# A change to a kernel

A Trainium2 kernel in raw Bass. Each change is traced through the code before it is run; then its result is given, and at the end why.

## The inputs

The reference program's inputs, by name, type and shape:

~~~text
x: float32 [4, 512, 512]
ctx_512: float32 [4, 512, 128]
L0_xattn_q_norm_w: float32 [512]
L0_xattn_k_norm_w: float32 [128]
L0_xattn_w_out: float32 [512, 512]
L0_ffn_W_router: float32 [512, 8]
L0_ffn_W_gate: float32 [512, 1376]
L0_ffn_W_up: float32 [512, 1376]
L0_ffn_W_down: float32 [1376, 512]
L0_ffn_sA_gate: float32 [512, 8]
L0_ffn_sB_gate: float32 [8, 1376]
L0_ffn_sA_up: float32 [512, 8]
L0_ffn_sB_up: float32 [8, 1376]
L0_ffn_sA_down: float32 [1376, 8]
L0_ffn_sB_down: float32 [8, 512]
L0_ffn_A_gate: float32 [8, 512, 8]
L0_ffn_B_gate: float32 [8, 8, 1376]
L0_ffn_A_up: float32 [8, 512, 8]
L0_ffn_B_up: float32 [8, 8, 1376]
L0_ffn_A_down: float32 [8, 1376, 8]
L0_ffn_B_down: float32 [8, 8, 512]
L0_ffn_expert_bias: float32 [8]
L1_xattn_W_k: float32 [128, 128]
L1_xattn_b_k: float32 [128]
L1_xattn_ln_gamma: float32 [512]
L1_xattn_ln_beta: float32 [512]
L1_ffn_router_w: float32 [64, 512]
L1_ffn_w_gate: float32 [64, 512, 192]
L1_ffn_w_up: float32 [64, 512, 192]
L1_ffn_w_down: float32 [64, 192, 512]
~~~

## The kernel

This version passes the check below. Parts that the changes do not touch are left out, as marked.

~~~python
import concourse.bass as bass
from concourse import mybir
F32 = mybir.dt.float32
F32R = mybir.dt.float32r
BF16 = mybir.dt.bfloat16
U32 = mybir.dt.uint32
ALU = mybir.AluOpType
ACT = mybir.ActivationFunctionType
AX = mybir.AxisListType.X
P = 128
B, T, C = 4, 512, 512
NT = T // P
KC = C // P
H, G = 16, 4
HPG = H // G
HD = C // H
CKV = G * HD
ROT = HD // 2
# ... lines 19 to 23 left out
WBG = KC * 2 * P
# ... lines 25 to 27 left out
E1, K1, F1, CAP = 64, 8, 192, 128
# ... lines 29 to 34 left out
class Chain:
# ... lines 36 to 41 left out
    def post(self, instruction):
        self.n += 1
        instruction.then_inc(self.sem, 1)
        return self.n
    def need(self, n):
        self.engine.wait_ge(self.sem, self.base + n)
    def end(self):
        assert self.n == self.per, (self.sem, self.n, self.per)
def build(nc, x, ctx_in, w, out, hx):
# ... lines 51 to 55 left out
        size = -(-size * mybir.dt.size(dt) // 32) * 32
        t = nc.alloc_sbuf_tensor_at(name, shape, dt, offset=place["at"])
        place["at"] += size
        assert place["at"] <= 229344, (name, place["at"])
        return t
    def sem(name):
        return nc.alloc_semaphore(name)
    PS = nc.alloc_psum_tensor("PS", [P, 8 * 512], F32)
    def bank(i, a=0, b=512, parts=P):
        return PS[0:parts, i * 512 + a:i * 512 + b]
    projected = PS[:, 2 * 512:4 * 512].rearrange("p (t c) -> p t c", t=NT)[:, :, 0:PJ]
    ident = sb("ident", [P, P])
    identb = sb("identb", [P, P], BF16)
    mask_qk = sb("mask_qk", [P, P], BF16)
    mask_kq = sb("mask_kq", [P, P], BF16)
    zrow = sb("zrow", [1, 512], BF16)
    dummy = sb("dummy", [P, 1])
    revt = sb("revt", [E1, T])
    KEYS = [sb(f"KEYS{i}", [E1, CAP + T]) for i in range(2)]
    LST = sb("LST", [E1, CAP])
    next8 = sb("next8", [E1, 8])
    mhalf = sb("mhalf", [P, 8])
    IDX = sb("IDX", [P, E1], U32)
    part3_base = place["at"]
    blockmask = sb("blockmask", [P, NT, P])
    sel = sb("sel", [P, HPG, P], F32R)
    cosw = sb("cosw", [P, NT, C])
    sinw = sb("sinw", [P, NT, C])
    cosk = sb("cosk", [P, NT, CKV])
    sink = sb("sink", [P, NT, CKV])
    woH = sb("woH", [P, KC, C], F32R)
    woL = sb("woL", [P, KC, C], F32R)
    acH = sb("acH", [P, KC, PJ], F32R)
    acL = sb("acL", [P, KC, PJ], F32R)
    bdH = sb("bdH", [LR, C], F32R)
    bdL = sb("bdL", [LR, C], F32R)
    wk = sb("wk", [CKV, CKV])
    bk_col = sb("bk_col", [P, 1])
    gam = sb("gam", [P, T])
    bet = sb("bet", [P, T])
    ebias = sb("ebias", [P, E0])
    rw = sb("rw", [P, KC, E1])
    X = sb("X", [P, NT, C])
    XIN = sb("XIN", [P, NT, C])
    CTX = sb("CTX", [P, NT, CKV])
    KVT = sb("KVT", [P, T])
    KV = sb("KV", [P, NT, CKV])
    V8 = sb("V8", [P, NT, HPG * (P + HD)])
    ST6 = sb("ST6", [P, NT, 6])
    MV = sb("MV", [P, NT, 2])
    sm = [sb(f"sm{i}", [P, NT]) for i in range(6)]
    XN = sb("XN", [P, NT, C])
    QR = sb("QR", [P, NT, C])
    KR = sb("KR", [P, NT, CKV])
    FST6 = sb("FST6", [P, 2 * NT, 6])
    FMV = sb("FMV", [P, 2 * NT, 2])
# ... lines 112 to 117 stand in the diff
    Y = sb("Y", [P, NT, T])
    HN = sb("HN", [P, NT, HROW])
    KS = sb("KS", [P, NT, P])
    QS = [sb(f"QS{n}", [P, NT, P]) for n in range(HPG)]
    KST = sb("KST", [P, T], F32R)
    QST = [sb(f"QST{n}", [P, T], F32R) for n in range(HPG)]
    NM = sb("NM", [P, NT * HPG])
    NM2 = sb("NM2", [P, P])
    RM = sb("RM", [P, T], F32R)
    SUMS = sb("SUMS", [P, T])
    UN = sb("UN", [P, T])
    RD = sb("RD", [P, NT * HPG])
    RDB = sb("RDB", [P, NT * HPG, HD])
    PT = sb("PT", [P, 10, P * HPG])
    OT = sb("OT", [P, G, T])
    pt_at = [0, 4, 7, 9]
    def PTj(j):
        return PT[:, pt_at[j]:pt_at[j] + NT - j, :].rearrange("p a b -> p (a b)").rearrange(
            "p (n q) -> p n q", n=HPG)
    place["at"] = region
    XTH = sb("XTH", [P, KC, T], F32R)
    XTL = sb("XTL", [P, KC, T], F32R)
    WRAW = [sb(f"WRAW{s}", [P, WCOLS]) for s in range(2)]
    WHI = [sb(f"WHI{s}", [P, WCOLS], F32R) for s in range(2)]
    WLO = [sb(f"WLO{s}", [P, WCOLS], F32R) for s in range(2)]
    SIL = sb("SIL", [P, T])
    HID = sb("HID", [P, T])
    HH = [sb(f"HH{s}", [P, T], F32R) for s in range(2)]
    HL = [sb(f"HL{s}", [P, T], F32R) for s in range(2)]
    LG = sb("LG", [P, NT, 2, LR])
    LXH = sb("LXH", [LR, 2, T], F32R)
    LXL = sb("LXL", [LR, 2, T], F32R)
    LDH = sb("LDH", [LR, T], F32R)
    LDL = sb("LDL", [LR, T], F32R)
    r8 = [sb(f"r8_{i}", [P, NT, E0]) for i in range(4)]
    top2 = sb("top2", [P, NT, 8])
    WX = sb("WX", [P, NT, LR])
    WXT = sb("WXT", [LR, T])
    LD = sb("LD", [LR, T])
    place["at"] = region
    XTF = sb("XTF", [P, KC, T])
    OT1 = sb("OT1", [P, T])
    SC = sb("SC", [P, NT, E1])
    SR = sb("SR", [P, NT, E1])
    MK = sb("MK", [P, NT, E1])
    t8 = sb("t8", [P, NT, 8])
    nmx = sb("nmx", [P, NT])
    ssum = sb("ssum", [P, NT])
    assert place["at"] <= region + 2 * KC * T * 4
    place["at"] = region
    wq_bc = sb("wq_bc", [P, C])
    wkn_bc = sb("wkn_bc", [P, CKV])
    cq = sb("cq", [P, NT, HD])
    sq = sb("sq", [P, NT, HD])
    ck = sb("ck", [P, NT, HD])
    sk = sb("sk", [P, NT, HD])
# ... lines 174 to 184 left out
    def row(g):
        return slice(g, g + 1) if isinstance(g, int) else bass.ds(g, 1)
# ... lines 187 to 190 left out
    names = ("x_loaded ctx_loaded rev_loaded f_in f_out f_dve alone_dve alone_pool alone_pe alone_sp "
             "qab_ready q_ready k_ready norm_in norm_out ctxT_ps ctxT_sb kvT_ps kv_ps kv_act kv_row "
# ... lines 193 to 201 left out
    S = {n: sem(n) for n in names}
# ... lines 203 to 213 left out
    def rotary_table(engine, kind, t):
# ... lines 215 to 217 left out
        def table(ap, a, b):
            return ap[:, t, a:b].unsqueeze(1).broadcast_to([P, nh, b - a])
        yield engine.tensor_tensor(heads(tab_c[:, t, :], 0, HD), heads(wt[:, :], 0, HD), table(c_, 0, HD), ALU.mult)
        yield engine.tensor_tensor(heads(tab_s[:, t, :], 0, ROT), heads(wt[:, :], ROT, HD), table(s_, 0, ROT), ALU.mult)
        yield engine.tensor_tensor(heads(tab_s[:, t, :], ROT, HD), heads(wt[:, :], 0, ROT), table(s_, ROT, HD), ALU.mult)
    def alone(engine, name):
        engine.sem_inc(S["alone_" + name], 1)
    def list_round(dve, n, c):
        step = Chain(dve, S["list_dve"], 6, n * 6)
        for h in range(2):
            src, dst = KEYS[h], KEYS[1 - h]
# ... lines 229 to 232 left out
            step(dve.tensor_copy(LST[:, bass.ds(16 * c + 8 * h, 8)], next8[:, :]))
# ... lines 234 to 240 left out
    with nc.Block() as block:
        @block.sync
        def _(sp):
            def load_batch(b):
                ctx_rows, x_rows = ((ap[b * T:(b + 1) * T, :] if isinstance(b, int) else ap[bass.ds(b * T, T), :])
                                    for ap in (ctx_in, x))
                sp.dma_start(CTX[:, :, :], rows(ctx_rows, NT)).then_inc(S["ctx_loaded"], 16)
                sp.dma_start(XIN[:, :, :], rows(x_rows, NT)).then_inc(S["x_loaded"], 16)
            load_batch(0)
            for dst, src in ((cq, w["cos_q"]), (sq, w["sin_q"]), (ck, w["cos_k"]), (sk, w["sin_k"])):
                sp.dma_start(dst[:, :, :], src).then_inc(tables_loaded, 16)
            for dst, src, n in ((wq_bc, w["wq"], C), (wkn_bc, w["wkn"], CKV)):
                sp.dma_start(dst[:, :], bcast(src, n)).then_inc(tables_loaded, 16)
            for dst, src in CONSTANTS:
                sp.dma_start(dst[(slice(None),) * len(src.shape)], src).then_inc(setup_loaded, 16)
            sp.dma_start(bk_col[:, :], w["bk"].rearrange("(p a) -> p a", a=1)).then_inc(setup_loaded, 16)
            for dst, src, n in ((gam, w["gamma"], T), (bet, w["beta"], T), (ebias, w["ebias"], E0)):
                sp.dma_start(dst[:, :], bcast(src, n)).then_inc(setup_loaded, 16)
            sp.wait_ge(setup_dve, 1)
            sp.dma_start(hx[NTOK:ROWS, :], ZR[:, :]).then_inc(S["hx_stored"], 16)
            sp.dma_start(out[NTOK:ROWS, :], ZR[:, 0:C]).then_inc(S["out_stored"], 16)
            with sp.Fori(0, B) as b:
                sp.wait_ge(S["v_ready"], 1 + G * (b + 1))
                alone(sp, "sp")
                sp.wait_ge(S["x1_ready"], 1 + NT * (b + 1))
                alone(sp, "sp")
                sp.dma_start(WRAW[0][:, :], w["ffn"][0:P, :]).then_inc(w_loaded[0], 16)
                sp.dma_start(WRAW[1][:, :], w["ffn"][P:2 * P, :]).then_inc(w_loaded[1], 16)
                load_batch(b + 1)
                sp.dma_start(revt[:, :], w["revt"][:, bass.ds(b * T, T)]).then_inc(S["rev_loaded"], 16)
                def load_w(f, slot):
                    sp.wait_ge(S["wg_hi"], 1 + b * NF + f - 1)
                    sp.wait_ge(S["wg_lo"], 1 + b * NF + f - 1)
                    sp.wait_ge(S["wd_hi"], 1 + b * NF + f - 1)
                    sp.wait_ge(S["wd_lo"], 1 + b * NF + f - 1)
                    alone(sp, "sp")
                    sp.dma_start(WRAW[slot][:, :], w["ffn"][bass.ds(f * P, P), :]).then_inc(w_loaded[slot], 16)
                with sp.Fori(1, NF // 2) as i:
                    load_w(2 * i, 0)
                    load_w(2 * i + 1, 1)
                load_w(NF - 1, 0)
                sp.wait_ge(S["key_ready"], 1 + b + 1)
                alone(sp, "sp")
                sp.dma_start(rows(hx[bass.ds(b * T, T), :], NT), HN[:, :, :]).then_inc(S["hx_stored"], 16)
                sp.dma_start(rows(out[bass.ds(b * T, T), :], NT), X[:, :, :]).then_inc(S["out_stored"], 16)
            sp.wait_ge(S["hx_stored"], 16 * (B + 1))
            sp.wait_ge(S["out_stored"], 16 * (B + 1))
        @block.gpsimd
        def _(pool):
            for name in S:
                if name not in BY_DMA:
                    pool.sem_inc(S[name], 1)
            for name in M:
                pool.sem_inc(M[name], 1)
            def front_power(fb, n):
                pool.wait_ge(S["f_in"], 1 + 2 * fb + n)
                if n == 1:
                    ins = pool.tensor_tensor(finv[:, :], fvar[:, :], mhalf[:, :], ALU.pow)
# ... lines 299 to 309 stand in the diff
                pool.wait_ge(S["stack_T"], 1 + 5 * gi)
                kin = KR[:, :, cols(g, HD)].unsqueeze(2).broadcast_to([P, NT, 2, HD])
                ks = KS[:, :, :].rearrange("p t (r s d) -> p t r s d", r=2, s=2)
                alone(pool, "pool")
                gstep(pool.tensor_copy(ks[:, :, :, 0, :].bitcast(F32R), kin))
                alone(pool, "pool")
                pool.tensor_tensor(ks[:, :, :, 1, :], kin, ks[:, :, :, 0, :], ALU.subtract).then_inc(S["stack_ready"], 1)
                for n in range(HPG):
                    qin = QR[:, :, cols(g, P, n * HD, HD)].unsqueeze(2).broadcast_to([P, NT, 2, HD])
                    qs = QS[n][:, :, :].rearrange("p t (s r d) -> p t s r d", r=2, s=2)
                    gstep(pool.tensor_copy(qs[:, :, 0, :, :].bitcast(F32R), qin))
                    alone(pool, "pool")
                    pool.tensor_tensor(qs[:, :, 1, :, :], qin, qs[:, :, 0, :, :], ALU.subtract).then_inc(S["stack_ready"], 1)
                gstep.end()
            def values(gi, g):
                pool.wait_ge(S["pv_ps"], 1 + gi)
                alone(pool, "pool")
                diagonal = V8[:, :, :].rearrange("p t (n c) -> p t n c", c=P + HD)[:, :, :, 0:HD]
                pool.tensor_copy(diagonal, CTX[:, :, cols(g, HD)].unsqueeze(2).broadcast_to(
                    [P, NT, HPG, HD])).then_inc(S["v_ready"], 1)
            def first_group(fb):
                pool.wait_ge(S["q_ready"], 1 + NT * (fb + 1))
                pool.wait_ge(S["k_ready"], 1 + fb + 1)
                stacks(fb * G, 0)
                values(fb * G, 0)
            front_power(0, 1)
            front_power(0, 2)
            pool.wait_ge(tables_loaded, 16 * 6)
            for t in range(NT - POOL_TABLES, NT):
# ... lines 339 to 345 stand in the diff
                    pool.wait_ge(S["norm_in"], 1 + 4 * b + n)
                    pool.tensor_tensor(sm[1][:, :], sm[0][:, :], mhalf[:, 0:NT], ALU.pow).then_inc(S["norm_out"], 1)
                def split_output(gi, g):
                    pool.wait_ge(S["o_ready"], 1 + gi + 1)
                    alone(pool, "pool")
                    pool.tensor_copy(OTH[:, row(g), :], OT[:, row(g), :]).then_inc(S["oT_hi"], 1)
                    pool.wait_ge(S["oT_hi"], 1 + (G - 1) * b + g + 1)
                    alone(pool, "pool")
                    pool.tensor_tensor(OTL[:, row(g), :], OT[:, row(g), :], OTH[:, row(g), :],
                                       ALU.subtract).then_inc(S["oT_lo"], 1)
                stacks(b * G + 1, 1)
                alone(pool, "pool")
                with pool.Fori(0, G - 2) as g:
                    stacks(b * G + g + 2, g + 2)
                    values(b * G + g + 1, g + 1)
                    split_output(b * G + g, g)
                values(b * G + G - 1, G - 1)
                split_output(b * G + G - 2, G - 2)
                pool.wait_ge(S["oT_lo"], 1 + (G - 1) * (b + 1))
                power(1)
                def hidden(f, slot):
                    pool.wait_ge(S["hid_ready"], 1 + b * NF + f + 1)
                    pool.wait_ge(S["dn_ps"], 1 + b * NF + f - 1)
                    hid_split(slot)
                def hid_split(slot):
                    alone(pool, "pool")
                    pool.tensor_copy(HH[slot][:, :], HID[:, :]).then_inc(S["hh_ready"], 1)
                def hidden_tail(f, slot):
                    pool.wait_ge(S["hh_ready"], 1 + b * NF + f + 1)
                    pool.tensor_tensor(HL[slot][:, :], HID[:, :], HH[slot][:, :], ALU.subtract).then_inc(S["hl_ready"], 1)
                pool.wait_ge(S["hid_ready"], 1 + b * NF + 1)
                pool.wait_ge(S["dn_ps"], 1 + b * NF)
                hid_split(0)
                hidden_tail(0, 0)
                front_power(b + 1, 1)
                def two_chunks(i):
                    for d in (1, 2):
                        hidden(2 * i + d, d % 2)
                        hidden_tail(2 * i + d, d % 2)
                        if d == 1 and isinstance(i, int):
                            front_power(b + 1, 2)
                    front_q(b + 1, i)
                two_chunks(0)
                alone(pool, "pool")
                with pool.Fori(1, NF // 2 - 1) as i:
                    two_chunks(i)
                for f in (NF - 2, NF - 1):
                    hidden(f, f % 2)
                    hidden_tail(f, f % 2)
                power(2)
                first_group(b + 1)
                power(3)
                power(4)
                pool.wait_ge(S["norm_out"], 1 + 4 * (b + 1))
        @block.scalar
        def _(act):
# ... lines 402 to 405 left out
            def first_group(fb):
                act.wait_ge(S["ctxT_ps"], 1 + fb + 1)
                act.activation(XN[:, 3, :], bank(5), ACT.Copy).then_inc(S["ctxT_sb"], 1)
                for item, bk in FIRST_STACKS:
                    if item == 3:
                        act.wait_ge(S["kvT_ps"], 1 + fb + 1)
                        act.activation(KVT[:, :], bank(5), ACT.Identity, bias=bk_col[:, 0:1]).then_inc(S["kv_act"], 1)
                    act.wait_ge(S["stack_T"], 1 + 5 * G * fb + item + 1)
                    act.activation(([KST] + QST)[item][:, :], bank(bk), ACT.Copy).then_inc(S["stack_sb_a"], 1)
                act.wait_ge(S["kv_ps"], 1 + fb + 1)
# ... lines 416 to 487 left out
                                   ACT.Copy).then_inc(S["xT3_sb"], 1)
                act.wait_ge(S["o1_ps"], 1 + b + 1)
                act.activation(OT1[:, :], bank(4), ACT.Copy, scale=float(C) ** -0.5).then_inc(S["o1_sb"], 1)
                first_group(b + 1)
                for t in range(NT):
                    act.wait_ge(S["y_ready"], 1 + NT * b + t + 1)
                    act.activation(Y[:, t, :], Y[:, t, :], ACT.Exp, bias=nmx[:, t:t + 1],
                                   accum_out=ssum[:, t:t + 1]).then_inc(S["e_ready"], 1)
                for t in range(NT):
                    act.wait_ge(S["xT4_ps"], 1 + NT * b + t + 1)
                    act.activation(XTF[:, :, t * P:(t + 1) * P], bank(4 + t).rearrange("p (k q) -> p k q", k=KC),
                                   ACT.Copy).then_inc(S["xT4_sb"], 1)
                act.wait_ge(S["lgt_max"], 1 + b + 1)
                act.activation(SC[:, :, :], SC[:, :, :], ACT.Exp).then_inc(S["lgt_exp"], 1)
                act.wait_ge(S["lgt_exp"], 1 + b + 1)
        @block.vector
        def _(dve):
            step = Chain(dve, S["dve_step"], DVE_B)
            gstep = Chain(dve, S["g_dve"], DVE_G)
            fstep = Chain(dve, S["f_dve"], KSTEPS["f_dve"])
            def sig(instruction, name, value):
                instruction.then_inc(S[name], 1)
                dve.wait_ge(S[name], 1 + value)
            def front_norms(fb):
                fstep.base, fstep.n = fb * KSTEPS["f_dve"], 0
                dve.wait_ge(S["ctx_loaded"], 16 * (fb + 1))
                dve.wait_ge(S["x_loaded"], 16 * (fb + 1))
                alone(dve, "dve")
                for i in range(2 * NT):
                    ins = dve.bn_stats(FST6[:, i, :], CTX[:, i, :] if i < NT else XIN[:, i - NT, :])
                    if i < 2 * NT - 1:
                        ins.then_inc(S["f_dve"], 1)
                        fstep.n += 1
                    else:
                        fstep(ins)
                for i in range(2 * NT):
                    alone(dve, "dve")
                    ins = dve.bn_aggr(FMV[:, i, :], FST6[:, i, :])
                    if i < 2 * NT - 1:
                        ins.then_inc(S["f_dve"], 1)
                        fstep.n += 1
                    else:
                        fstep(ins)
                fstep(dve.tensor_tensor(fscale[:, :], FMV[:, 0:NT, 0], FMV[:, 0:NT, 0], ALU.mult))
                fstep(dve.tensor_tensor(fscale[:, :], fscale[:, :], FMV[:, 0:NT, 1], ALU.add))
                fstep(dve.tensor_scalar(fvar[:, 0:NT], fscale[:, :], EPS_RMS, None, ALU.add))
                sig(dve.tensor_scalar(fvar[:, NT:2 * NT], FMV[:, NT:2 * NT, 1], EPS_LN, None, ALU.add),
                    "f_in", 2 * fb + 1)
            def front_scales(fb):
                dve.wait_ge(S["f_out"], 1 + 2 * fb + 1)
                fstep(dve.tensor_tensor(fscale[:, :], finv[:, NT:2 * NT], finv[:, NT:2 * NT], ALU.mult))
                fstep(dve.tensor_tensor(fscale[:, :], fscale[:, :], FMV[:, NT:2 * NT, 1], ALU.mult))
                sig(dve.tensor_scalar(fvar2[:, :], fscale[:, :], EPS_RMS, None, ALU.add), "f_in", 2 * fb + 2)
                dve.wait_ge(S["f_out"], 1 + 2 * fb + 2)
                fstep(dve.tensor_tensor(fscale[:, :], finv[:, NT:2 * NT], fms[:, :], ALU.mult))
            def rotary(xm, qa, qb, tab_c, tab_s, last):
                hv = lambda ap, a, z: ap.rearrange("p (h d) -> p h d", d=HD)[:, :, a:z]
# ... lines 545 to 562 stand in the diff
                rotary(XW, QA, QB, flat(cosk[:, :, :]), flat(sink[:, :, :]), fstep)
                sig(dve.tensor_tensor(flat(KR[:, :, :]), QA, QB, ALU.add), "k_ready", fb + 1)
            setup = Chain(dve, setup_dve, None)
# ... lines 566 to 587 stand in the diff
            dve.wait_ge(setup_act, 4)
            setup(dve.tensor_tensor(woL[:, :, :], wo_raw[:, :, :], woH[:, :, :], ALU.subtract))
            setup(dve.tensor_tensor(acL[:, :, :], ac_raw[:, :, :], acH[:, :, :], ALU.subtract))
            setup(dve.tensor_tensor(bdL[:, :], bd_raw[:, :], bdH[:, :], ALU.subtract))
            with dve.Fori(0, B) as b:
                step.base, step.n = b * DVE_B, 0
                norms = [0]
                def inverse_root():
                    dve.wait_ge(S["norm_out"], 1 + 4 * b + norms[0])
                def stats(tile, make, name):
                    for t in range(NT + 1):
                        if t < NT:
                            make(t)
                        if t > 0:
                            dve.wait_ge(S[name], 1 + NT * b + t)
                            n = step.post(dve.bn_stats(ST6[:, t - 1, :], tile(t - 1)))
                    step.need(n)
                    alone(dve, "dve")
                    for t in range(NT):
                        n = step.post(dve.bn_aggr(MV[:, t, :], ST6[:, t, :]))
                    step.need(n)
                def variances(eps):
                    norms[0] += 1
                    sig(dve.tensor_scalar(sm[0][:, :], MV[:, :, 1], eps, None, ALU.add), "norm_in", 4 * b + norms[0])
                def layer_norm(make, name, dst, ready):
                    stats(lambda t: X[:, t, :], make, name)
                    variances(EPS_LN)
                    inverse_root()
                    for t in range(NT):
                        dve.tensor_scalar(dst[:, t, 0:C], X[:, t, :], MV[:, t, 0:1], sm[1][:, t:t + 1],
                                          ALU.subtract, ALU.mult).then_inc(S[ready], 1)
                    dve.wait_ge(S[ready], 1 + NT * (b + 1))
                step(dve.memset(NM2[:, :], 0.0))
                alone(dve, "dve")
                def maxima(gi):
                    for i, (t, n0, nh, at, width) in enumerate(MAX_UNITS):
                        dve.wait_ge(S["s_ps"], 1 + MU * gi + i + 1)
                        src = PS[:, at:at + nh * width].rearrange("p (n k) -> p n k", n=nh)[:, :, 0:(t + 1) * P]
                        dve.tensor_reduce(NM[:, t * HPG + n0:t * HPG + n0 + nh], src, AX, ALU.max,
                                          negate=True).then_inc(S["s_max"], 1)
                    dve.wait_ge(S["s_max"], 1 + MU * (gi + 1))
                    dve.wait_ge(S["mt_ps"], 1 + gi)
                    gstep(dve.tensor_copy(NM2[:, 0:16].bitcast(F32R), NM[:, :]))
                    sig(dve.tensor_tensor(NM2[:, 32:48], NM[:, :], NM2[:, 0:16], ALU.subtract), "nm_ready", gi + 1)
                    dve.wait_ge(S["mt_ps"], 1 + gi + 1)
                    sig(dve.tensor_tensor(RM[:, :].rearrange("p (t q) -> p t q", t=NT),
                                          bank(3, 0, P).unsqueeze(1).broadcast_to([P, NT, P]), blockmask[:, :, :],
                                          ALU.mult), "rm_ready", gi + 1)
                def normalise(gi, g):
                    dve.wait_ge(S["sums_T"], 1 + gi + 1)
                    dve.wait_ge(S["inv_ps"], 1 + gi)
                    ones = bank(0).rearrange("p (t n d) -> p t n d", t=NT, n=HPG)
                    gstep(dve.reciprocal(RD[:, :].rearrange("p (t n) -> p t n", t=NT), ones[:, :, :, 0]))
                    sig(dve.tensor_copy(RDB[:, :, :], RD[:, :].unsqueeze(2).broadcast_to([P, NT * HPG, HD])),
                        "sums_inv", gi + 1)
                    dve.wait_ge(S["oT_lo"], 1 + (G - 1) * b)
# ... lines 644 to 646 left out
                    sig(dve.tensor_tensor(OT[:, row(g), :], bank(1).unsqueeze(1), UN[:, :].unsqueeze(1), ALU.mult),
# ... lines 648 to 651 left out
                with dve.Fori(0, G - 1) as g:
# ... lines 653 to 655 left out
                    for i, (item, bk, dst) in enumerate(((2, 2, QST[1]), (4, 5, QST[3]))):
                        dve.wait_ge(S["stack_T"], 1 + 5 * (gi + 1) + item + 1)
                        sig(dve.tensor_copy(dst[:, :], bank(bk)), "stack_sb_d", DVE_STACKS * b + 2 * g + i + 1)
# ... lines 659 to 664 left out
                sig(dve.tensor_tensor(OTL[:, G - 1, :], OT[:, G - 1, :], OTH[:, G - 1, :], ALU.subtract),
                    "oT_last_lo", b + 1)
                dve.wait_ge(S["out_stored"], 16 * (b + 1))
                def x1(t):
                    dve.wait_ge(S["op_ps"], 1 + NT * b + t + 1)
                    dve.tensor_tensor(X[:, t, :], bank(2 + t), XIN[:, t, :], ALU.add).then_inc(S["x1_ready"], 1)
                layer_norm(x1, "x1_ready", XN, "xn_ready")
                for t in range(NT):
                    dve.wait_ge(S["xT_hi"], 1 + NT * b + t + 1)
                    sl = slice(t * P, (t + 1) * P)
                    sig(dve.tensor_tensor(XTL[:, :, sl], bank(4 + t).rearrange("p (k q) -> p k q", k=KC),
                                          XTH[:, :, sl], ALU.subtract), "xT_lo", NT * b + t + 1)
                def w_rest(n, slot, a, z, hi, lo):
                    dve.wait_ge(S[hi], 1 + b * NF + n + 1)
                    sig(dve.tensor_tensor(WLO[slot][:, a:z], WRAW[slot][:, a:z], WHI[slot][:, a:z], ALU.subtract),
                        lo, b * NF + n + 1)
                w_rest(0, 0, 0, WD, "wg_hi", "wg_lo")
                n = step.post(dve.memset(WX[:, :, 0:R0], 1.0 / R0))
                dve.wait_ge(S["sig_ready"], 1 + b + 1)
                step(dve.tensor_scalar(r8[1][:, :, :], r8[0][:, :, :], 1.0, None, ALU.add))
                step(dve.reciprocal(r8[0][:, :, :], r8[1][:, :, :]))
                step(dve.tensor_tensor(r8[1][:, :, :], r8[0][:, :, :],
                                       ebias[:, :].unsqueeze(1).broadcast_to([P, NT, E0]), ALU.add))
                alone(dve, "dve")
                for t in range(NT):
                    n = step.post(dve.max(top2[:, t, :], r8[1][:, t, :]))
                step.need(n)
                step(dve.memset(top2[:, :, 2:8], ABSENT))
                alone(dve, "dve")
                for t in range(NT):
                    n = step.post(dve.match_replace(r8[2][:, t, :], top2[:, t, :], r8[1][:, t, :], ABSENT))
                step.need(n)
                step(dve.tensor_tensor(r8[3][:, :, :], r8[2][:, :, :], r8[1][:, :, :], ALU.not_equal))
                step(dve.tensor_tensor(r8[2][:, :, :], r8[3][:, :, :], r8[0][:, :, :], ALU.mult))
                step(dve.tensor_reduce(sm[2][:, :], r8[2][:, :, :], AX, ALU.add))
                step(dve.tensor_scalar(sm[3][:, :], sm[2][:, :], 1e-8, float(R0), ALU.add, ALU.mult))
                step(dve.reciprocal(sm[2][:, :], sm[3][:, :]))
                step(dve.tensor_tensor(r8[3][:, :, :], r8[2][:, :, :],
                                       sm[2][:, :].unsqueeze(2).broadcast_to([P, NT, E0]), ALU.mult))
                step(dve.tensor_copy(WX[:, :, R0:LR].rearrange("p t (e r) -> p t e r", e=E0),
                                     r8[3][:, :, :].unsqueeze(3).broadcast_to([P, NT, E0, R0])))
                sig(dve.tensor_tensor(LG[:, :, :, :], projected[:, :, E0:PJ].rearrange("p t (h r) -> p t h r", h=2),
                                      WX[:, :, :].unsqueeze(2).broadcast_to([P, NT, 2, LR]), ALU.mult),
                    "lg_ready", b + 1)
                def chunk(f, slot, last=False, meanwhile=lambda: None):
                    if not last:
                        w_rest(f + 1, 1 - slot, 0, WD, "wg_hi", "wg_lo")
                    w_rest(f, slot, WD, WCOLS, "wd_hi", "wd_lo")
                    meanwhile()
                    dve.wait_ge(S["sil_ready"], 1 + b * NF + f + 1)
                    dve.wait_ge(S["up_ps"], 1 + b * NF + f + 1)
                    dve.wait_ge(S["hl_ready"], 1 + b * NF + f)
                    sig(dve.tensor_tensor(HID[:, :], SIL[:, :], bank(1), ALU.mult), "hid_ready", b * NF + f + 1)
                for h in range(2):
                    dve.wait_ge(S["lx_hi"], 1 + 2 * b + h + 1)
                    sig(dve.tensor_tensor(LXL[:, h, :], bank(6 + h, parts=LR), LXH[:, h, :], ALU.subtract),
                        "lx_lo", 2 * b + h + 1)
                step(dve.tensor_copy(KEYS[0][:, 0:CAP], LST[:, :]))
                chunk(0, 0)
                front_norms(b + 1)
                fdone = KSTEPS["f_dve"] - 3 * NT - 4
                def two_chunks(i):
                    for d in (1, 2):
                        chunk(2 * i + d, d % 2)
                        if d == 1 and isinstance(i, int):
                            front_scales(b + 1)
# ... lines 731 to 736 stand in the diff
                with dve.Fori(1, NF // 2 - 1) as i:
# ... lines 738 to 743 stand in the diff
                dve.wait_ge(S["ha_ps"], 1 + b + 1)
                dve.wait_ge(S["wxT_sb"], 1 + b + 1)
                sig(dve.tensor_tensor(LD[:, :], bank(2, parts=LR), WXT[:, :], ALU.mult), "ld_ready", b + 1)
                dve.wait_ge(S["ld_hi"], 1 + b + 1)
                sig(dve.tensor_tensor(LDL[:, :], LD[:, :], LDH[:, :], ALU.subtract), "ld_lo", b + 1)
                def x2(t):
                    dve.wait_ge(S["ffn_ps"], 1 + NT * b + t + 1)
                    dve.tensor_tensor(X[:, t, :], bank(4 + t), X[:, t, :], ALU.add).then_inc(S["x2_ready"], 1)
                layer_norm(x2, "x2_ready", XN, "xn3_ready")
                stats(bank, lambda t: None, "sim_ps")
                variances(EPS_SIM)
                scaled, shifted, peaks = [0] * NT, [0] * NT, 0
                for t in range(NT):
                    scaled[t] = step.post(dve.scalar_tensor_tensor(
                        out=Y[:, t, :], in0=bank(t), scalar=MV[:, t, 0:1], in1=gam[:, :],
                        op0=ALU.subtract, op1=ALU.mult))
                inverse_root()
                for t in range(NT + 1):
                    if t < NT:
                        step.need(scaled[t])
                        shifted[t] = step.post(dve.scalar_tensor_tensor(
                            out=Y[:, t, :], in0=Y[:, t, :], scalar=sm[1][:, t:t + 1], in1=bet[:, :],
                            op0=ALU.mult, op1=ALU.add))
                    if t > 0:
                        step.need(shifted[t - 1])
                        dve.tensor_reduce(nmx[:, t - 1:t], Y[:, t - 1, :], AX, ALU.max,
                                          negate=True).then_inc(S["y_ready"], 1)
                dve.wait_ge(S["e_ready"], 1 + NT * (b + 1))
                step(dve.reciprocal(sm[2][:, :], ssum[:, :]))
                def x3(t):
                    dve.scalar_tensor_tensor(out=X[:, t, :], in0=Y[:, t, :], scalar=sm[2][:, t:t + 1],
                                             in1=X[:, t, :], op0=ALU.mult, op1=ALU.add).then_inc(S["x3_ready"], 1)
                dve.wait_ge(S["hx_stored"], 16 * (b + 1))
                layer_norm(x3, "x3_ready", HN, "xn4_ready")
                dve.wait_ge(S["lgt_ps"], 1 + b + 1)
                lg = bank(4, 0, NT * E1).rearrange("p (t e) -> p t e", t=NT)
                step(dve.tensor_reduce(sm[2][:, :], lg, AX, ALU.max))
                sig(dve.tensor_tensor(SC[:, :, :], lg, sm[2][:, :].unsqueeze(2).broadcast_to([P, NT, E1]),
                                      ALU.subtract), "lgt_max", b + 1)
                dve.wait_ge(S["lgt_exp"], 1 + b + 1)
                step(dve.tensor_reduce(sm[2][:, :], SC[:, :, :], AX, ALU.add))
                step(dve.reciprocal(sm[3][:, :], sm[2][:, :]))
                step(dve.tensor_tensor(SC[:, :, :], SC[:, :, :], sm[3][:, :].unsqueeze(2).broadcast_to([P, NT, E1]),
                                       ALU.mult))
                alone(dve, "dve")
                for t in range(NT):
                    n = step.post(dve.max(t8[:, t, :], SC[:, t, :]))
                step.need(n)
                alone(dve, "dve")
                for t in range(NT):
                    n = step.post(dve.match_replace(SR[:, t, :], t8[:, t, :], SC[:, t, :], -1.0))
                step.need(n)
                sig(dve.tensor_scalar(MK[:, :, :], SR[:, :, :], 0.0, None, ALU.is_lt), "mk_ready", b + 1)
                step(dve.tensor_tensor(SR[:, :, :], MK[:, :, :], SC[:, :, :], ALU.mult))
                step(dve.tensor_reduce(sm[2][:, :], SR[:, :, :], AX, ALU.add))
                step(dve.tensor_scalar(sm[3][:, :], sm[2][:, :], 1e-20, None, ALU.add))
                step(dve.reciprocal(sm[2][:, :], sm[3][:, :]))
                step(dve.tensor_tensor(HN[:, :, C:HROW], SR[:, :, :],
                                       sm[2][:, :].unsqueeze(2).broadcast_to([P, NT, E1]), ALU.mult))
                dve.wait_ge(S["rev_loaded"], 16 * (b + 1))
                dve.wait_ge(S["mk_ps"], 1 + b + 1)
                sig(dve.tensor_tensor(KEYS[0][:, CAP:CAP + T], bank(5, parts=E1), revt[:, :],
# ... lines 806 to 808 left out
        def _(pe):
# ... lines 810 to 819 left out
            def masks(at, nh, width, c, mask):
                per = min(nh, 512 // width)
                for n in range(0, nh, per):
                    blocks = PS[:, at + n * width:at + (n + per) * width].rearrange("p (n k) -> p n k", n=per)
                    pe.matmul(blocks[:, :, c:c + P], identb[:, :], mask[:, :].unsqueeze(1).broadcast_to(
# ... lines 825 to 836 left out
            def first_group(fb, o1_read):
                pe.wait_ge(S["ctx_loaded"], 16 * (fb + 1))
# ... lines 839 to 843 left out
                stack_T(fb * G, FIRST_STACKS[0:3])
                pe.wait_ge(S["ctxT_sb"], 1 + fb + 1)
                ctxT = XN[:, 3, :]
                pe.matmul(bank(5), wk[:, :], ctxT, start=True, stop=True).then_inc(S["kvT_ps"], 1)
                for i in (3, 4):
                    pe.wait_ge(S["stack_sb_a"], 1 + ACT_STACKS * fb + i - 2)
                    stack_T(fb * G, FIRST_STACKS[i:i + 1])
                pe.wait_ge(S["stack_sb_a"], 1 + ACT_STACKS * fb + 3)
                pe.wait_ge(S["kv_act"], 1 + fb + 1)
# ... lines 853 to 862 left out
            with pe.Fori(0, B) as b:
# ... lines 864 to 879 left out
                def times_v(gi, *units):
                    for u in units:
# ... lines 882 to 888 left out
                        for n in range(n0, n0 + nh):
                            mm = pe.matmul(bank(6 + n // 2, j * P, T), V8[:, j, n * P:(n + 1) * P], PTj(j)[:, n, :],
# ... lines 891 to 980 left out
                for t in range(NT):
                    pe.wait_ge(S["xn_ready"], 1 + NT * b + t + 1)
                    for k in range(KC):
                        mm = pe.transpose(bank(4 + t, k * P, (k + 1) * P), XN[:, t, k * P:(k + 1) * P], ident[:, :])
# ... lines 985 to 993 left out
                def gate_up(f, slot, parts="weights lora"):
                    hi, lo = WHI[slot], WLO[slot]
                    pe.wait_ge(S["wg_lo"], 1 + b * NF + f + 1)
                    for h, (bk, free, done) in enumerate(((0, "sil_ready", "gate_ps"), (1, "hid_ready", "up_ps"))):
                        if "weights" in parts:
                            pe.wait_ge(S[free], 1 + b * NF + f)
                            for k in range(KC):
                                c0 = k * 2 * P + h * P
                                three(bank(bk), (hi[:, c0:c0 + P], lo[:, c0:c0 + P]), (XTH[:, k, :], XTL[:, k, :]),
                                      k == 0, False)
                        if "lora" in parts:
                            c0 = WBG + h * P
                            three(bank(bk), (hi[0:LR, c0:c0 + P], lo[0:LR, c0:c0 + P]), (LXH[:, h, :], LXL[:, h, :]),
# ... lines 1007 to 1052 left out
                for t in range(NT):
                    pe.wait_ge(S["xn3_ready"], 1 + NT * b + t + 1)
                    for k in range(KC):
                        mm = pe.transpose(bank(t, k * P, (k + 1) * P), XN[:, t, k * P:(k + 1) * P], ident[:, :])
# ... lines 1057 to 1114 left out
    with nc.Block() as block:
# ... lines 1116 to 1132 left out
        def _(pool):
# ... lines 1134 to 1141 left out
            def scatter(e, s, first=False):
# ... lines 1143 to 1148 left out
                pool.indirect_dma_start(out=out, out_offset=bass.IndirectOffsetOnAxis(ap=IDX1[s][:, 0:1], axis=0),
                                        in_=YE[s % 4][:, :], in_offset=None, compute_op=ALU.add,
# ... lines 1151 to 1167 left out
        def _(pe):
# ... lines 1169 to 1198 left out
            pe.transpose(bank(0, 0, E1), LST[:, :], ident[0:E1, 0:E1]).then_inc(lst_ps, 1)
# ... lines 1200 to 1241 left out
        def _(dve):
            dve.tensor_copy(KEYS[0][:, 0:CAP], LST[:, :]).then_inc(lst_ready, 1)
            dve.wait_ge(lst_ready, 1)
            done = 6 * B * (NF // 2 - 1) * 2
            step = Chain(dve, S["list_dve"], 2 * CAP // 8, done)
            for c in range(CAP // 8):
                src, dst, group = KEYS[c % 2], KEYS[1 - c % 2], LST[:, 8 * c:8 * c + 8]
# ... lines 1249 to 1254 left out
            step = Chain(dve, S["list_dve"], 4, done + 2 * CAP // 8)
            lt = bank(0, 0, E1)
            step(dve.tensor_scalar(lv[:, :], lt, 0.0, None, ALU.is_gt))
            step(dve.tensor_scalar(LT[:, :], lt, -1.0, float(2 * NTOK), ALU.mult, ALU.add))
            step(dve.tensor_scalar(LT[:, :], LT[:, :], dummy[:, 0:1], None, ALU.subtract))
            step(dve.tensor_tensor(LT[:, :], LT[:, :], lv[:, :], ALU.mult))
            dve.tensor_scalar(IDX[:, :], LT[:, :], dummy[:, 0:1], None, ALU.add).then_inc(idx_ready, 1)
# ... lines 1262 to 1285 left out
def shape_constants():
# ... lines 1287 to 1303 left out
    inv = (np.float32(1.0) / np.float32(10000.0) ** (np.arange(0, HD, 2, dtype=np.float32) / np.float32(HD)))
# ... lines 1305 to 1307 left out
    sin = sin * np.where(np.arange(HD) < ROT, -1.0, 1.0)
    tiled = lambda a: np.ascontiguousarray(a.astype(np.float32).reshape(NT, P, HD).transpose(1, 0, 2))
    scale = float(HD) ** -0.5
# ... lines 1311 to 1361 left out
~~~

## The check

Each version is built for the chip and then run in the instruction-level simulator with its race detector on. The run must end, and the outputs must be finite and agree with the reference within bounds. A version can fail by a data race, a semaphore race, a deadlock, NaN or inf, wrong values, a read of memory that it has not written, or a refusal by the build. The simulator fills memory that was never written with NaN and refuses most reads of bytes that still belong to an earlier tile.

## Change 1, to the kernel above

~~~diff
--- before.py
+++ after.py
@@ -112,6 +112,7 @@
     fvar, finv = sb("fvar", [P, 2 * NT]), sb("finv", [P, 2 * NT])
     fvar2, fscale, fms = sb("fvar2", [P, NT]), sb("fscale", [P, NT]), sb("fms", [P, NT])
     XW, QA, QB = XN[:, 0, :], XN[:, 1, :], XN[:, 2, :]
+    FIRST_QAB = ((QA, QB), (XN[:, 3, :], X[:, 0, :]))
     region = place["at"]
     OTH = sb("OTH", [P, KC, T], F32R)
     OTL = sb("OTL", [P, KC, T], F32R)
@@ -299,11 +300,11 @@
                 else:
                     ins = pool.tensor_tensor(fms[:, :], fvar2[:, :], mhalf[:, 0:NT], ALU.pow)
                 ins.then_inc(S["f_out"], 1)
-            def front_q(fb, t):
+            def front_q(fb, t, qab=(QA, QB)):
                 pool.wait_ge(S["qab_ready"], 1 + NT * fb + t + 1)
                 if not isinstance(t, int):
                     alone(pool, "pool")
-                pool.tensor_tensor(QR[:, row(t), :], QA.unsqueeze(1), QB.unsqueeze(1), ALU.add).then_inc(S["q_ready"], 1)
+                pool.tensor_tensor(QR[:, row(t), :], qab[0].unsqueeze(1), qab[1].unsqueeze(1), ALU.add).then_inc(S["q_ready"], 1)
             gstep = Chain(pool, S["g_pool"], POOL_G)
             def stacks(gi, g):
                 gstep.base, gstep.n = gi * POOL_G, 0
@@ -339,7 +340,7 @@
                 for operation in rotary_table(pool, "q", t):
                     operation.then_inc(tables_made, 1)
             for t in range(NT):
-                front_q(0, t)
+                front_q(0, t, FIRST_QAB[t % len(FIRST_QAB)])
             first_group(0)
             with pool.Fori(0, B) as b:
                 def power(n):
@@ -545,18 +546,16 @@
                 fstep(dve.tensor_tensor(qa, xm, tab_c, ALU.mult))
                 fstep(dve.tensor_tensor(hv(qb, 0, ROT), hv(xm, ROT, HD), hv(tab_s, 0, ROT), ALU.mult))
                 last(dve.tensor_tensor(hv(qb, ROT, HD), hv(xm, 0, ROT), hv(tab_s, ROT, HD), ALU.mult))
-            def front_q(fb, t):
+            def front_q(fb, t, qab=(QA, QB)):
                 if isinstance(t, int):
                     xt, sc, mn, tc, ts = XIN[:, t, :], fscale[:, t:t + 1], FMV[:, NT + t, 0:1], cosw[:, t, :], sinw[:, t, :]
                 else:
                     xt, sc, mn = (XIN[:, bass.ds(t, 1), :].rearrange("p t c -> p (t c)"), fscale[:, bass.ds(t, 1)],
                                   FMV[:, bass.ds(NT + t, 1), 0])
                     tc, ts = (tab[:, bass.ds(t, 1), :].rearrange("p t c -> p (t c)") for tab in (cosw, sinw))
-                dve.wait_ge(S["q_ready"], 1 + NT * fb + t)
                 fstep(dve.tensor_scalar(XW, xt, mn, sc, ALU.subtract, ALU.mult))
-                rotary(XW, QA, QB, tc, ts, lambda ins: sig(ins, "qab_ready", NT * fb + t + 1))
+                rotary(XW, *qab, tc, ts, lambda ins: sig(ins, "qab_ready", NT * fb + t + 1))
             def front_k(fb):
-                dve.wait_ge(S["q_ready"], 1 + NT * (fb + 1))
                 flat = lambda ap: ap.rearrange("p t c -> p (t c)")
                 fstep(dve.tensor_tensor(XW.rearrange("p (t c) -> p t c", t=NT), CTX[:, :, :],
                                         finv[:, 0:NT].unsqueeze(2).broadcast_to([P, NT, CKV]), ALU.mult))
@@ -566,22 +565,26 @@
             setup(dve.memset(ZR[:, :], 0.0))
             setup(dve.memset(zrow[:, :], 0.0))
             setup(dve.memset(mhalf[:, :], -0.5))
+            front_norms(0)
             setup(dve.memset(V8[:, :, :], 0.0))
+            front_scales(0)
+            setup.post(dve.memset(LST[:, :], 0.0))
+            setup.post(dve.memset(KEYS[0][:, CAP:CAP + T], 0.0))
             for n in range(HPG):
                 c0 = n * P + (n * HD + P // 2) % P
-                setup(dve.memset(V8[:, :, c0:c0 + HD], 1.0))
-            setup(dve.memset(LST[:, :], 0.0))
-            setup(dve.memset(KEYS[0][:, CAP:CAP + T], 0.0))
-            front_norms(0)
-            front_scales(0)
+                setup.post(dve.memset(V8[:, :, c0:c0 + HD], 1.0))
             dve.wait_ge(tables_loaded, 16 * 6)
             for t in range(NT):
                 for kind in ("k", "q") if t < NT - POOL_TABLES else ("k",):
                     for operation in rotary_table(dve, kind, t):
-                        setup(operation)
+                        setup.post(operation)
+            setup.need(setup.n)
             dve.wait_ge(tables_made, 3 * POOL_TABLES)
             for t in range(NT):
-                front_q(0, t)
+                if t >= len(FIRST_QAB):
+                    dve.wait_ge(S["q_ready"], 1 + t - len(FIRST_QAB) + 1)
+                front_q(0, t, FIRST_QAB[t % len(FIRST_QAB)])
+            dve.wait_ge(S["q_ready"], 1 + NT - 1)
             front_k(0)
             fstep.end()
             dve.wait_ge(setup_loaded, SETUP_LOADED)
@@ -731,6 +734,7 @@
                         list_round(dve, (NF // 2 - 1) * 2 * b + 2 * i + d - 1, 2 * i + d - 1)
                         if d == 2:
                             fstep.base, fstep.n = (b + 1) * KSTEPS["f_dve"] + fdone + i * 3, 0
+                            dve.wait_ge(S["q_ready"], 1 + NT * (b + 1) + i)
                             front_q(b + 1, i)
                 two_chunks(0)
                 alone(dve, "dve")
@@ -738,6 +742,7 @@
                     two_chunks(i)
                 chunk(NF - 2, 1)
                 fstep.base, fstep.n = (b + 1) * KSTEPS["f_dve"], fdone + 3 * NT
+                dve.wait_ge(S["q_ready"], 1 + NT * (b + 2))
                 front_k(b + 1)
                 fstep.end()
                 chunk(NF - 1, 0, last=True)
~~~

### Trace

1. The diff, hunk by hunk.
 - Hunk 1: new tuple `FIRST_QAB`, slot 0 = (XN[:,1], XN[:,2]), slot 1 = (XN[:,3,:], X[:,0,:]).
 - Hunk 2: Pool's `front_q` takes its two sources as `qab`; `q_ready` is incremented as before.
 - Hunk 3: Pool's prologue alternates the slots by t.
 - Hunk 4: DVE's `front_q` and `front_k` lose their `q_ready` waits; `rotary` writes `*qab`.
 - Hunk 5: DVE's prologue is reordered; several memsets and table operations use `setup.post`; new `q_ready` waits.
 - Hunks 6 and 7: the removed waits reappear in the batch loop.

2. Do the moved waits keep their values? In the loop, `1 + NT * (b + 1) + i` equals the old `1 + NT * fb + t` for fb=b+1, t=i. Before `front_k(b + 1)`, `1 + NT * (b + 2)` equals the old `1 + NT * (fb + 1)`. Both stand directly in front of the calls, so those paths are unchanged.

3. The prologue's slot reuse: Pool first adds 1 to every semaphore of `S` that is not in `BY_DMA`, so `q_ready` starts at 1.
 - t=0 and t=1 run without a wait, on slots 0 and 1.
 - t=2 waits for `1 + 2 - 2 + 1` = 2, which means Pool's t=0 add is finished and slot 0 is free.
 - t=3 waits for 3, so the t=1 add is finished and slot 1 is free.
 - `front_k(0)` waits for `1 + NT - 1` = 4, so t=2 has been added. It writes QA and QB, which are slot 0, while t=3 may still read XN[:,3] and X[:,0]. There is no overlap.
 XW is shared by all trips, but only DVE touches it, and `sig` waits for the last rotary operation before the next write. Between DVE and Pool the two slots are properly guarded.

4. Do posted operations in `setup` lose an order that is needed? The zeroing `setup(dve.memset(V8[:, :, :], 0.0))` still waits, so the 1.0 blocks land afterwards. LST, KEYS[0][:, CAP:] and the four V8 blocks are disjoint. `rotary_table` yields three operations whose outputs are `tab_c[:, t]` and the two halves of each head of `tab_s[:, t]`; none reads another's output. `setup.need(setup.n)` closes all of them before `front_q` reads a table, and `tables_made` covers Pool's share.

5. Does `front_norms(0)` now run before something it needs? It waits for `ctx_loaded` and `x_loaded`, and writes FST6, FMV, fscale and fvar. Pool's power operations read `mhalf`, whose memset is waited for by `setup(...)` before `f_in` is raised. `values(0, 0)` on Pool writes V8 after `q_ready` reaches 5, which lies behind `setup.need`. The `f_dve` chain keeps its number of steps: three per `front_q`, as before.

6. New operands: X[:,0,:] and XN[:,3,:] are [128, 512] fp32 SBUF rows starting at partition 0, so DVE and Pool may use them, and both DVE inputs start in one quadrant. No space is added.
 X[:,0,:]: the next printed writer is `x1`, on DVE after `op_ps`, with `X` stored to `out` later still. Pool's reads end by `q_ready` = 5, which first precedes the stacks and hence the attention results. That use closes.

7. XN[:,3,:]: who else touches it in the prologue? In ScalarE's `first_group(fb)`:
 `act.wait_ge(S["ctxT_ps"], 1 + fb + 1)`
 `act.activation(XN[:, 3, :], bank(5), ACT.Copy).then_inc(S["ctxT_sb"], 1)`.
 On TensorE `ctxT = XN[:, 3, :]` is read by `pe.matmul(bank(5), wk[:, :], ctxT, ...)`. So the transposed context lives in the row that slot 1 uses at t=1 and t=3, for the same fb=0.

8. Is ScalarE's write ordered after Pool's t=3 read? Its only printed wait is `ctxT_ps`. TensorE raises that in `first_group`, whose printed start is `pe.wait_ge(S["ctx_loaded"], 16 * (fb + 1))`. The context is then transposed ahead of `stack_T(fb * G, FIRST_STACKS[0:3])`, since `ctxT_sb` is awaited right after those stacks. That transposition needs CTX and the identity, neither of which depends on `q_ready` or `qab_ready`. The stack wait, which does follow `q_ready` through Pool's `stacks`, comes after the increment of `ctxT_ps` in program order, so it cannot hold that increment back. The five lines before `stack_T`, and the startup lines of TensorE and ScalarE, are left out; the printed ones contain no wait on DVE's front.

9. Could the order run the other way, with DVE's writes after TensorE has read ctxT? No. That matmul follows `stack_T`, which needs Pool's stacks, which come after `q_ready` = 5 and so after DVE's t=3 write. If ScalarE copies early, DVE overwrites ctxT before the matmul and KVT is wrong; if the copy falls in the middle, Pool adds context data into QR.
 The old prologue used only XN rows 0 to 2, so row 3 belonged to ctxT alone. In the loop, the default `qab` keeps that separation.

10. The engines run independently and only semaphores order them, as the Trainium skill's architecture page states. Two writers, ScalarE and DVE, on XN[:,3,:] with no printed semaphore path between them are therefore a race in SBUF.
 Could transitivity help? DVE's later `dve.wait_ge(setup_act, 4)` comes after `front_k(0)` and covers only ScalarE's setup casts. It orders nothing here.

11. Weighing: slot reuse, moved waits and posted setup all close. What remains is XN[:,3,:], shared by the second slot and the transposed context of batch 0. The unordered accesses would be met first, before any comparison of values. A left-out startup wait of TensorE on DVE's whole setup would cure it, and that is the main doubt. The forecast is a data race.

Verdict before the run: it fails with a data race (chance of passing: 22 in 100).

### Result

The version failed with a data race.

~~~text
RaceCondition: Single-core race (core 0)
WRITE(XN_94) without proper synchronization with prior op WRITE(XN_94) which is Activation instruction #5, but this WRITE is only synchronized with Activation instructions through #0.
Prior Instruction I-830 : ACT Activation wait:S[ctxT_ps]>=2 out=[dt.float32@XN_94_set+1536:[[2048, 128], [1, 512]]] in=[dt.float32@PS_set+2560:[[4096, 128], [1, 512]], 0, 1, 0] func=ActivationFunctionType.Copy  update:S[ctxT_sb]++1
Current Instruction I-1294 : DVE TensorTensor wait:S[f_dve]>=26 out=[dt.float32@XN_94_set+1536:[[2048, 128], [1, 512]]] in=[dt.float32@XN_94_set:[[2048, 128], [1, 512]], dt.float32@cosw_64_set+512:[[2048, 128], [1, 512]]] op=AluOpType.mult  update:S[f_dve]++1
~~~

## Trying a fix

Steps 7 to 9 found this. Prior I-830 is ScalarE's ctxT copy (`ctxT_ps` >= 2); current I-1294 is DVE's first rotary product at t=1 (`cosw_64_set+512`, `f_dve` >= 26). Both write XN at 1536, row 3. Slot 1 needs another row; X[:, 1, :] serves.

~~~diff
--- before.py
+++ after.py
@@ -113,5 +113,5 @@
     fvar2, fscale, fms = sb("fvar2", [P, NT]), sb("fscale", [P, NT]), sb("fms", [P, NT])
     XW, QA, QB = XN[:, 0, :], XN[:, 1, :], XN[:, 2, :]
-    FIRST_QAB = ((QA, QB), (XN[:, 3, :], X[:, 0, :]))
+    FIRST_QAB = ((QA, QB), (X[:, 1, :], X[:, 0, :]))
     region = place["at"]
     OTH = sb("OTH", [P, KC, T], F32R)
~~~

In the prologue, row 3 of XN again belongs to ctxT alone, while both slots and their waits stay. The new row has the same shape and start partition, adds no space and no semaphore count, and is next written by `x1`, behind the attention results that need `q_ready`. The risk is a left-out alias or startup use of X, which the first race could have hidden for X[:, 0, :] as well. Likely none exists, so a pass is expected. Chance of passing: 87 in 100.

The patched version passed the check.

The pass confirms that row 3 of XN was the fault and that X[:, 1, :] is free in the prologue as far as the check sees; the patched version was not run on a chip. The patch cures the fault: both slots and the moved waits stay, no order is added and nothing of the change is given up. The forecast's "Likely none exists" was a guess at left-out lines about X, which the passing run bears out.

## Why change 1 failed

Engines run independently and only semaphores order them, by the Trainium skill's architecture page, so a borrowed row needs a semaphore path to each of its users. Before the change the prologue's front used only rows 0 to 2 of XN, which left row 3 to ScalarE and TensorE.

A chip would be exposed too: `ctxT = XN[:, 3, :]` feeds the `kvT_ps` matmul, so rotary data written after the copy can replace the context. Not run there.

The trace in hindsight. The forecast of the trace was right, and for the true cause. Steps 7 to 9 decided it. Step 8 rested partly on the five left-out lines before `stack_T` and on unseen startup waits; the message settles that doubt, since DVE was synchronized only through Activation #0.

Step 10 holds in that `setup_act` is awaited after `front_k(0)`. Recounting step 3, the waits 2, 3 and 4 are right for t=2, t=3 and `front_k`. The message reports t=1, one of the two uses that step 7 lists. The patched version keeps X[:, 0, :], whose use step 6 had closed, and its pass agrees with that.

Step 11 is wrong on one point: a wait of TensorE on DVE's whole setup would not be enough. In the printed lines DVE waits for `q_ready` only up to 4, before `front_k(0)`, so Pool's t=3 read of XN[:, 3, :] would still be unordered with ScalarE's copy. A wait for `q_ready` = 5 ahead of the copy would order it.

To carry over. When a change borrows an existing buffer row as a second scratch slot, list every other write and read of that row, under any alias. Then find the order, by one semaphore wait or a chain of them where engines differ, that holds each other write apart from the new reads and writes, and each other read apart from the new writes.
